# A change to a kernel

A Trainium2 kernel in Tile for eight cores. Each change is traced through the code before it is run; then its result is given, and at the end why.

## The inputs

From the reference program:

~~~python
kernel_name = 'mk_seq_postln_d1_jaxref_r8_38d937'
~~~

The reference program's inputs, by name, type and shape, before any split over the cores:

~~~text
L0_attn_u: bfloat16 [4, 1024, 128]
L0_attn_W_in: bfloat16 [256, 128]
L0_attn_log_lambda: bfloat16 [256]
L0_attn_W_out: bfloat16 [128, 256]
L0_attn_D: bfloat16 [128]
L0_ffn_ln1_w: bfloat16 [128]
L0_ffn_ln2_w: bfloat16 [128]
L0_ffn_Wq: bfloat16 [128, 128]
L0_ffn_bq: bfloat16 [128]
L0_ffn_Wk: bfloat16 [128, 32]
L0_ffn_bk: bfloat16 [32]
L0_ffn_Wv: bfloat16 [128, 32]
L0_ffn_bv: bfloat16 [32]
L0_ffn_qn_w: bfloat16 [8]
L0_ffn_kn_w: bfloat16 [8]
L0_ffn_Wg: bfloat16 [8, 8]
L0_ffn_bg: bfloat16 [8]
L0_ffn_Wo: bfloat16 [128, 128]
L0_ffn_bo: bfloat16 [128]
L0_ffn_Wr: bfloat16 [128, 8]
L0_ffn_br: bfloat16 [8]
L0_ffn_W1: bfloat16 [8, 128, 512]
L0_ffn_b1: bfloat16 [8, 512]
L0_ffn_W2: bfloat16 [8, 256, 128]
L0_ffn_b2: bfloat16 [8, 128]
~~~

## The kernel

This version passes the check below.

~~~python
import numpy as np
import ml_dtypes
import concourse.bass as bass
from concourse import mybir
BF = mybir.dt.bfloat16
F32 = mybir.dt.float32
I32 = mybir.dt.int32
ACTF = mybir.ActivationFunctionType
ALU = mybir.AluOpType
P = 128
NEG = -1.0e30
FILL = 368
LIM = 60.0
LIM_BITS = int(np.float32((LIM / 8.0 ** 0.5) ** 0.5).view(np.int32))
def input_shard_spec():
    return {"L0_attn_u": (("core_a", "core_b"), None, None)}
def _tables():
    inv_freq = 1.0 / 10000.0 ** (np.arange(0, 8, 2, dtype=np.float64) / 8.0)
    rope = np.zeros((2, P, 4, 2, 3, 8), np.float32)
    p = np.arange(P)
    for par in range(2):
        for c in range(4):
            toks = [256 * c + 2 * p + par]
            for b in range(2):
                toks.append(128 * (2 * c + b) + 2 * (p % 64) + np.where(p < 64, par, 1 - par))
            for h in range(3):
                f = toks[h][:, None] * inv_freq[None, :]
                rope[par, :, c, 0, h, :] = np.concatenate([np.cos(f), np.cos(f)], 1)
                rope[par, :, c, 1, h, :] = np.concatenate([-np.sin(f), np.sin(f)], 1)
    causal = np.zeros((2, P, P), np.float32)
    for par in range(2):
        keys = 2 * (p % 64) + np.where(p < 64, par, 1 - par)
        causal[par] = np.where(keys[None, :] <= 2 * (p[:, None] % 64) + par, 0.0, NEG)
    bdmask = (p[:, None] // 8 == p[None, :] // 8).astype(np.float32)
    rep = (np.arange(8)[:, None] == p[None, :] % 8).astype(np.float32)
    keep = np.where(causal[:, 0:64] == 0.0, 3.0e38, 0.0).transpose(0, 2, 1)
    return rope, causal, keep, bdmask, rep
def kernel(tc, ins, outs):
    nc = tc.nc
    bf = ml_dtypes.bfloat16
    rope_np, causal_np, keep_np, bd_np, rep_np = _tables()
    rk_np = np.concatenate([rope_np.reshape(2, P, 192), causal_np, keep_np], 2)
    rope_d = nc.inline_tensor(rk_np.astype(bf), "rope_c")
    bd_d = nc.inline_tensor(bd_np.astype(bf), "bd_c")
    rep_d = nc.inline_tensor(rep_np.astype(bf), "rep_c")
    u, W_in, ll, W_out, D = (ins["L0_attn_" + n] for n in ("u", "W_in", "log_lambda", "W_out", "D"))
    (ln1_w, ln2_w, Wq, bq, Wk, bk, Wv, bv, qn_w, kn_w, Wg, bg, Wo, bo, Wr, br, W1, b1, W2, b2) = (
        ins["L0_ffn_" + n]
        for n in "ln1_w ln2_w Wq bq Wk bk Wv bv qn_w kn_w Wg bg Wo bo Wr br W1 b1 W2 b2".split()
    )
    out = outs[0]
    E_ = mybir.EngineType
    V, S, G, T = nc.vector, nc.scalar, nc.gpsimd, nc.tensor
    def col(ap):
        return ap[:].unsqueeze(1)
    def row(ap, n=P):
        return ap[:].partition_broadcast(n)
    with (
        tc.sbuf_pool(name="const", bufs=1) as cp,
        tc.sbuf_pool(name="work", bufs=2) as wp,
        tc.sbuf_pool(name="pt", bufs=4) as pp,
        tc.psum_pool(name="ps_s", bufs=2) as ps_s,
        tc.psum_pool(name="ps_a", bufs=1) as ps_a,
        tc.psum_pool(name="ps_m", bufs=3) as ps_m,
    ):
        def mm(o, l, r, start=True, stop=True, **k):
            return T.matmul(o, l, r, start=start, stop=stop, skip_group_check=True, **k)
        def psm(shape, dt=F32):
            return ps_m.tile(shape, dt, name="psm", tag="psm")
        def ct(shape, dt, name):
            return cp.tile(shape, dt, name=name)
        u_nat = ct([P, 8, P], BF, "u_nat")
        uv = u[0].rearrange("(b p) d -> p b d", p=P)
        win_nat = ct([P, 2, P], BF, "win_nat")
        wout_nat = ct([P, P, 2], BF, "wout_nat")
        llt = ct([P, 2], BF, "llt")
        Dt = ct([P, 1], BF, "Dt")
        l1 = ct([P, 2], BF, "l1")
        wqkv_n = ct([P, 192], BF, "wqkv_n")
        bqkv = ct([P, 192], BF, "bqkv")
        wqk = ct([P, 2, 8], BF, "wqk")
        rk = ct([P, 384], BF, "rk")
        sm8 = ct([8, 12], BF, "sm8")
        eyeb = ct([P, P], BF, "eyeb")
        eye = ct([P, P], F32, "eye")
        onec = ct([P, 1], BF, "onec")
        epsc = ct([P, 3], F32, "epsc")
        qpd = ct([P, 4, 4, 128], BF, "qpd")
        kpd = ct([P, 8, 128], BF, "kpd")
        vaug = ct([P, 8, 4, 9], BF, "vaug")
        lam = ct([P, 2], F32, "lam")
        oml = ct([P, 2], F32, "oml")
        el = ct([P, 2], F32, "el")
        winT = ct([P, 256], BF, "winT")
        uT = ct([P, 4, 2, 64, 2], BF, "uT")
        xs = [ct([P, 4, 2, 64, 2], BF, f"xs{h}") for h in range(2)]
        KT = ct([P, 8, 4, P], BF, "KT")
        Q4 = ct([P, 4, 4, P], BF, "Q4")
        x1b = ct([P, 4, P], F32, "x1b")
        x1s = ct([P, 4, P], F32, "x1s")
        rope = ct([P, 4, 2, 24, 8], BF, "rope")
        w8 = ct([P, 8], F32, "w8")
        woc = ct([P, 2, P], BF, "woc")
        wot = ct([P, 2, P], F32, "wot")
        wom = ct([P, 2], F32, "wom")
        Df = ct([P, 2], F32, "Df")
        dc = ct([P, P], BF, "dc")
        l1f = ct([P, 2], F32, "l1f")
        wqkv = ct([P, 192], BF, "wqkv")
        rep = ct([8, P], BF, "rep")
        bdm = ct([P, P], BF, "bdm")
        bo_b = ct([P, P], BF, "bo_b")
        wo_n = ct([P, P], BF, "wo_n")
        wr_n = ct([P, 8], BF, "wr_n")
        br_b = ct([P, 8], BF, "br_b")
        w1 = ct([P, 8, 512], BF, "w1")
        w2 = ct([P, 8, 2, P], BF, "w2")
        b1p = ct([16, 512], BF, "b1p")
        b2p = ct([16, P], BF, "b2p")
        wmax = ct([1, 1], F32, "wmax")
        run = ct([P, 9], F32, "run")
        tri = ct([P, 2, P], F32, "tri")
        smax = ct([P, 4, 16], F32, "smax")
        wz = ct([P, 512], BF, "wz")
        wgr = ct([8, 16, 8], BF, "wgr")
        wgbd = ct([P, P], BF, "wgbd")
        bgn = ct([P, 1], F32, "bgn")
        wrf = ct([P, 8], F32, "wrf")
        gather = [ct([P, 8, P], BF, f"gather{c}") for c in range(4)]
        mine = [ct([P, P], BF, f"mine{c}") for c in range(4)]
        rkv = rk[:, 0:192].rearrange("p (c t h d) -> p c t h d", c=4, t=2, h=3)
        kpv = kpd[:].rearrange("p b (g r) -> p b g r", g=4)
        qpv = qpd[:].rearrange("p c j (g r) -> p c (j g) r", g=4)
        spar = nc.gpsimd.partition_id() % 2
        tpar = nc.tensor.partition_id() % 2
        tpar = nc.tensor.snap(tpar)
        toth = nc.tensor.snap(1 - tpar)
        def half(t, c, sel):
            return t[:, c, :, :, bass.ds(sel, 1)]
        def loads():
            D_ = nc.sync.dma_start
            D_(out=u_nat[:, 0:2, :], in_=uv[:, 0:2, :])
            nc.scalar.dma_start(out=wqk[:, 1, :], in_=row(kn_w))
            D_(out=wqk[:, 0, :], in_=row(qn_w))
            nc.scalar.dma_start(out=llt[:], in_=ll[:].rearrange("(p h) -> p h", h=2))
            D_(out=win_nat[:], in_=W_in[:, :].rearrange("(p h) d -> p h d", h=2))
            S.preload_act_table_set("natural_log_exp_and_others")
            D_(out=wout_nat[:], in_=W_out[:, :].rearrange("d (p h) -> d p h", h=2))
            nc.gpsimd.dma_start(
                out=rk[:], in_=rope_d[bass.ds(spar, 1), :, :].rearrange("o p a -> (o p) a"),
            )
            G.memset(qpd[:, 2:4], 0.0)
            D_(out=Dt[:], in_=col(D))
            D_(out=u_nat[:, 2:4, :], in_=uv[:, 2:4, :])
            D_(out=wqkv_n[:, 0:128], in_=Wq[:, :])
            D_(out=wqkv_n[:, 128:160], in_=Wk[:, :])
            D_(out=wqkv_n[:, 160:192], in_=Wv[:, :])
            D_(out=l1[:, 0:1], in_=col(ln1_w))
            D_(out=u_nat[:, 4:6, :], in_=uv[:, 4:6, :])
            D_(out=bqkv[:, 0:128], in_=row(bq))
            D_(out=bqkv[:, 128:160], in_=row(bk))
            D_(out=bqkv[:, 160:192], in_=row(bv))
            D_(out=u_nat[:, 6:8, :], in_=uv[:, 6:8, :])
            D_(out=sm8[:, 2:3], in_=col(bg))
            D_(out=sm8[:, 3:11], in_=Wg[:, :])
            D_(out=rep[:], in_=rep_d[:, :])
            D_(out=bdm[:], in_=bd_d[:, :])
            D_(out=l1[:, 1:2], in_=col(ln2_w))
            D_(out=bo_b[:], in_=row(bo))
            D_(out=wo_n[:], in_=Wo[:, :])
            D_(out=wr_n[:], in_=Wr[:, :])
            D_(out=br_b[:], in_=row(br))
            D_(out=w1[:], in_=W1[:, :, :].rearrange("e d f -> d e f"))
            D_(out=w2[:], in_=W2[:, :, :].rearrange("e (h f) d -> f e h d", h=2))
            D_(out=b1p[0:8, :], in_=b1[:, :])
            D_(out=b2p[8:16, :], in_=b2[:, :])
        def expand_rope(c):
            for t in range(2):
                wr_ = wp.tile([P, 1, 8], F32, name="wr_")
                G.tensor_tensor(wr_[:, 0, :], rkv[:, c, t, 0, :], w8[:], ALU.mult)
                G.tensor_copy(rope[:, c, t, 0:16, :], wr_[:].to_broadcast([P, 16, 8]))
            for t in range(2):
                G.tensor_copy(
                    rope[:, c, t, 16:24, :].rearrange("p (b g) d -> p b g d", b=2),
                    rkv[:, c, t, 1:3, :].unsqueeze(2).to_broadcast([P, 2, 4, 8]),
                )
        heads = {}
        def head_in(c):
            pt = psm([P, 1024], BF)
            for b in range(2):
                T.transpose(pt[:, 128 * b : 128 * b + 128], u_nat[:, 2 * c + b, :], eyeb[:])
            S.activation(uT[:, c].rearrange("p a b c -> p (a b c)"), pt[:, 0:256], ACTF.Copy)
        def head_proj(c):
            heads[c] = up = ps_s.tile([P, 2, 256], F32, name="hd", tag="sps")
            for h in range(2):
                mm(up[:, h, :], winT[:, 128 * h : 128 * h + 128], uT[:, c].rearrange("p a b c -> p (a b c)"))
        def head_out(c):
            up = cp.tile([P, 2, 256], F32, name=f"up{c}")
            S.activation(up[:], heads[c][:], ACTF.Copy)
            heads[c] = up
        def scan(c, h):
            up = heads[c]
            init = 0.0 if c == 0 else xs[h][:, c - 1, 1, 63, 1:2]
            V.tensor_tensor_scan(
                xs[h][:, c].rearrange("p a b c -> p (a b c)"),
                lam[:, h : h + 1].to_broadcast([P, 256]),
                up[:, h, :], init, ALU.mult, ALU.add,
            )
        def prep(c, lite=False):
            yield 0
            zc = psm([P, 512])
            zcv = zc[:, 0:256].rearrange("p (b s i) -> p b s i", b=2, s=2)
            sels = ((0, tpar), (1, toth))
            for s_, sel in sels:
                mm(zcv[:, :, s_, :], dc[:], half(uT, c, sel), start=(s_ == 0), stop=False)
                mm(zcv[:, :, s_, :], eyeb[:], half(uT, c, sel), start=False, stop=False)
            for h in range(2):
                for s_, sel in sels:
                    mm(zcv[:, :, s_, :], woc[:, h, :], half(xs[h], c, sel), start=False, stop=(h == 1))
            yield 1
            z32 = wp.tile([P, 2, 2, 64], F32, name="z32")
            zv = z32[:].rearrange("p a b c -> p (a b c)")
            if c < 2:
                S.activation(zv, zc[:, 0:256], ACTF.Copy)
            else:
                V.tensor_copy(zv, zc[:, 0:256])
            yield 0
            zof = wp.tile([P, 2, 64], F32, name="zof")
            zcb = wp.tile([P, 3, 2, 64], BF, name="zcb")
            zcv2 = zcb[:].rearrange("p k b i -> p k (b i)")
            zsq = wp.tile([P, 3, 2, 64], BF, name="zsq")
            zsv = zsq[:].rearrange("p k b i -> p k (b i)")
            V.tensor_copy(zcb[:, 0:2].rearrange("p k b i -> p (k b i)"), zv)
            if c < 2:
                S.activation(zsq[:, 0:2].rearrange("p k b i -> p (k b i)"), zv, ACTF.Square)
            else:
                V.tensor_tensor(zsq[:, 0:2].rearrange("p k b i -> p (k b i)"), zv, zv, ALU.mult)
            V.tensor_copy(zcb[:, 2], zcb[:, 0:2, 0, :])
            V.tensor_copy(zsq[:, 2], zsq[:, 0:2, 0, :])
            G.tensor_copy(zof[:], z32[:, :, 0, :])
            yield 1
            qk = zc
            st = zc[:, 256:259]
            zo = zc[:, 260:388]
            for b in range(2):
                mm(st[:, b : b + 1], zsv[:, b], onec[:])
            for b in range(2):
                o = qk[:, 128:256].rearrange("p (t b n) -> p b t n", t=2, b=2)[:, b]
                mm(o, zcv2[:, b], wqkv[:, 128:192].rearrange("p (t n) -> p t n", t=2))
            mm(qk[:, 0:128], zcv2[:, 2], wqkv[:, 0:128])
            mm(st[:, 2:3], zsv[:, 2], onec[:])
            if c >= 2 and not lite:
                T.transpose(zo, zof[:].rearrange("p b i -> p (b i)"), eye[:])
            yield 1
            vv = wp.tile([P, 4], F32, name="vv")
            S.activation(vv[:, 0:3], st, ACTF.Ln, scale=1.0 + 1e-6, bias=epsc[:, 0:1])
            av = wp.tile([P, 4], F32, name="av")
            S.activation(av[:, 0:3], vv[:, 0:3], ACTF.Exp, scale=-0.5)
            S.activation(vv[:, 3:4], st[:, 2:3], ACTF.Ln, bias=epsc[:, 1:2])
            S.activation(av[:, 3:4], vv[:, 3:4], ACTF.Exp, scale=-0.5)
            yield 1
            yield 2
            X = wp.tile([P, 192], BF, name="X")
            V.scalar_tensor_tensor(X[:, 0:128], qk[:, 0:128], av[:, 2:3], bqkv[:, 0:128], ALU.mult, ALU.add)
            for b in range(2):
                V.scalar_tensor_tensor(
                    X[:, 128 + 32 * b : 160 + 32 * b], qk[:, 128 + 32 * b : 160 + 32 * b], av[:, b : b + 1],
                    bqkv[:, 128:160], ALU.mult, ALU.add,
                )
            sq = wp.tile([P, 192], BF, name="sq")
            V.tensor_tensor(sq[:], X[:], X[:], ALU.mult)
            t1 = wp.tile([P, 192], BF, name="t1")
            V.tensor_tensor(t1[:], X[:], rope[:, c, 0].rearrange("p h d -> p (h d)"), ALU.mult)
            ss = wp.tile([P, 24], F32, name="ss")
            V.tensor_reduce(ss[:], sq[:].rearrange("p (h d) -> p h d", d=8), mybir.AxisListType.X, ALU.add)
            for b in range(2):
                V.scalar_tensor_tensor(
                    vaug[:, 2 * c + b, :, 0:8],
                    qk[:, 192 + 32 * b : 224 + 32 * b].rearrange("p (g d) -> p g d", d=8), av[:, b : b + 1],
                    bqkv[:, 160:192].rearrange("p (g d) -> p g d", d=8), ALU.mult, ALU.add,
                )
            yield 1
            if c < 2 and not lite:
                T.transpose(zo, zof[:].rearrange("p b i -> p (b i)"), eye[:])
            t2 = wp.tile([P, 192], BF, name="t2")
            t2v = t2[:].rearrange("p (h a d) -> p h a d", a=2, d=4)
            Xv = X[:].rearrange("p (h a d) -> p h a d", a=2, d=4)
            rv = rope[:, c, 1].rearrange("p h (a d) -> p h a d", a=2)
            for a in range(2):
                V.tensor_tensor(t2v[:, :, a, :], Xv[:, :, 1 - a, :], rv[:, :, a, :], ALU.mult)
            V.tensor_tensor(t1[:], t1[:], t2[:], ALU.add)
            yield 1
            yield 2
            S.activation(ss[:], ss[:], ACTF.Ln, scale=1.0 / 8, bias=epsc[:, 2:3])
            rr = wp.tile([P, 24], F32, name="rr")
            S.activation(rr[:], ss[:], ACTF.Exp, scale=-0.5)
            yield 1
            yield 2
            V.tensor_tensor(
                kpv[:, 2 * c : 2 * c + 2, :, 0:8],
                t1[:, 128:192].rearrange("p (b g d) -> p b g d", b=2, d=8),
                rr[:, 16:24].rearrange("p (b g) -> p b g", b=2).unsqueeze(3).to_broadcast([P, 2, 4, 8]),
                ALU.mult,
            )
            V.tensor_tensor(
                qpd[:, c].rearrange("p j (g r) -> p j g r", g=4)[:, :, :, 0:8],
                t1[:, 0:128].rearrange("p (g j d) -> p j g d", j=4, d=8),
                rr[:, 0:16].rearrange("p (g j) -> p j g", j=4).unsqueeze(3).to_broadcast([P, 4, 4, 8]),
                ALU.mult,
            )
            if c and not lite:
                V.tensor_scalar(x1s[:, c, :], zo, av[:, 3:4], None, ALU.mult)
            yield 1
            tk = psm([P, 1024], BF)
            if c == 0:
                tq = ps_s.tile([P, 2, 512], F32, name="tq", tag="sps")[:, 0, :].bitcast(BF)
            elif c == 1:
                tq = psm([P, 1024], BF)
            else:
                tq = tk[:, 256:768]
            for b in range(2):
                T.transpose(tk[:, 128 * b : 128 * b + 128], kpd[:, 2 * c + b, :], eyeb[:])
            for j in range(4):
                T.transpose(tq[:, 128 * j : 128 * j + 128], qpd[:, c, j, :], eyeb[:])
            yield 1
            def keys(g):
                r = slice(32 * g, 32 * g + 32)
                o, i = KT[r, 2 * c : 2 * c + 2, g, :], tk[r, 0:256].rearrange("p (b k) -> p b k", b=2)
                if c == 0 and g < 2:
                    S.activation(o, i, ACTF.Copy)
                else:
                    V.tensor_copy(o, i)
            keys(0)
            keys(1)
            if c == 1:
                S.activation(Q4[:, c].rearrange("p j q -> p (j q)"), tq[:, 0:512], ACTF.Copy)
            else:
                V.tensor_copy(Q4[:, c].rearrange("p j q -> p (j q)"), tq[:, 0:512])
            keys(2)
            keys(3)
            if c == 0 and not lite:
                V.tensor_scalar(x1s[:, c, :], zo, av[:, 3:4], None, ALU.mult)
            yield 1
        units = [(c, kb, gp) for c in range(4) for kb in range(2 * c + 2) for gp in range(2)]
        accs, prs, Os, spss = {}, {}, {}, {}
        busy = []
        def late(i):
            c, kb, gp = units[i]
            return kb >= 2 * c and (0 < c < 3)
        def score(i):
            c, kb, gp = units[i]
            q0 = 64 if kb == 2 * c + 1 else 0
            sps = spss[i] = ps_s.tile([P, 2, 4, P], F32, name="sps", tag="sps")
            for gi in range(2):
                mm(sps[:, gi, :, q0:128], KT[:, kb, 2 * gp + gi, :], Q4[:, c, :, q0:128], stop=kb < 2 * c or late(i))
                if kb >= 2 * c and not late(i):
                    mm(sps[:, gi, :, q0 : q0 + 64], rk[:, 192:320],
                       eyeb[:, 0:64].unsqueeze(1).to_broadcast([P, 4, 64]), start=False)
        def score_bound():
            V.tensor_reduce(wmax[:], wqk[0:1].rearrange("p a b -> p (a b)"), mybir.AxisListType.X, ALU.max,
                            apply_absolute_value=True)
        def big_scores():
            v = nc.values_load(wmax[:].bitcast(I32), engines=[E_.PE, E_.Activation, E_.DVE, E_.Pool])
            return v > LIM_BITS
        def row_max(c):
            for j in range(4):
                for b in range(c + 1):
                    t = ps_s.tile([P, 2, 4, P], F32, name="smx", tag="sps")
                    for k in range(2):
                        mm(t[:, k], Q4[:, c, j, :], KT[:, 2 * b + k, :, :])
                    if b == c:
                        V.tensor_tensor(t[:], t[:], tri[:].unsqueeze(2).to_broadcast([P, 2, 4, P]), ALU.add)
                    V.tensor_reduce(
                        smax[:, b, 4 * j : 4 * j + 4], t[:].rearrange("p b g k -> p g b k"), mybir.AxisListType.XY, ALU.max,
                    )
            V.tensor_reduce(
                qpv[:, c, :, 8], smax[:, 0 : c + 1, :].rearrange("p b h -> p h b"), mybir.AxisListType.X, ALU.max, negate=True,
            )
        def expo(i):
            c, kb, gp = units[i]
            q0 = 64 if kb == 2 * c + 1 else 0
            sps = spss.pop(i)
            pr = prs[i] = pp.tile([P, 2, 4, P], BF, name="pr")
            S.activation(
                pr[:].rearrange("p a j q -> p (a j) q")[:, :, q0:128],
                sps[:].rearrange("p a j q -> p (a j) q")[:, :, q0:128],
                ACTF.Exp,
            )
            if late(i):
                dq = pr[:].rearrange("p a j q -> p (a j) q")[:, :, q0 : q0 + 64]
                G.tensor_tensor(dq.bitcast(mybir.dt.int16), dq.bitcast(mybir.dt.int16),
                                rk[:, 320:384].bitcast(mybir.dt.int16).unsqueeze(1).to_broadcast([P, 8, 64]), ALU.min)
        def fill(c, k=1):
            for _ in range(k):
                mm(accs[c][:, 144 : 144 + FILL], eyeb[:], wz[:, 0:FILL], start=False, stop=False)
        def weigh(i):
            c, kb, gp = units[i]
            q0 = 64 if kb == 2 * c + 1 else 0
            pr = prs.pop(i)
            if c not in accs:
                accs[c] = ps_a.tile([P, 512], F32, name="acc", tag="acc")
            acc = accs[c][:, 0:144].rearrange("p (h d) -> p h d", d=9)
            last = kb == 2 * c + 1
            for gi in range(2):
                g = 2 * gp + gi
                for j in range(4):
                    mm(
                        acc[q0:128, 4 * g + j, :], pr[:, gi, j, q0:128], vaug[:, kb, g, :],
                        start=(kb == 0 and g == 0 and j == 0), stop=last,
                    )
            if busy:
                busy.clear()
            elif not (last and (gp == 1 or c == 3)):
                fill(c)
            if last and gp == 1:
                rden = wp.tile([P, 16], F32, name="rden")
                V.reciprocal(rden[:], acc[:, :, 8])
                O = Os[c] = wp.tile([P, 16, 8], BF, name="O")
                V.tensor_tensor(O[:], acc[:, :, 0:8], rden[:].unsqueeze(2).to_broadcast([P, 16, 8]), ALU.mult)
        def post(c):
            O = Os.pop(c)
            tail = c == 3
            def idle(k):
                if tail:
                    fill(3, k)
            pa = psm([P, 512])
            oT_ = pa[:, 0:64].bitcast(BF)
            T.transpose(oT_, O[:].rearrange("p h d -> p (h d)"), eyeb[:])
            G.tensor_tensor(x1b[:, c, :], x1s[:, c, :], bo_b[:], ALU.add)
            yield 1
            OT = wp.tile([P, P], BF, name="OT")
            V.tensor_copy(OT[:], oT_)
            yield 1
            gp_ = pa[:, 128:256]
            mm(gp_, wgbd[:], OT[:])
            xT = ps_s.tile([P, 512], F32, name="xT", tag="sps")[:, 0:128] if tail else pa[:, 0:128]
            if tail:
                mm(xT, x1b[:, c, :], eye[:], start=True, stop=False)
            idle(5)
            yield 1
            tg = wp.tile([P, P], F32, name="tg")
            S.activation(tg[:], gp_, ACTF.Exp, bias=bgn[:], scale=-1.0)
            yield 0 if tail else 1
            S.activation(tg[:], tg[:], ACTF.Ln, bias=1.0)
            yield 0
            S.activation(tg[:], tg[:], ACTF.Exp, scale=-1.0)
            yield 1
            if tail:
                yield 2
            og = wp.tile([P, P], BF, name="og")
            V.tensor_tensor(og[:], tg[:], OT[:], ALU.mult)
            yield 1
            if not tail:
                mm(xT, x1b[:, c, :], eye[:], start=True, stop=False)
            mm(xT, wo_n[:], og[:], start=False, stop=True)
            ao = pa[:, 256:384]
            mm(ao, og[:], wo_n[:])
            idle(2)
            yield 1
            xTf = wp.tile([P, P], F32, name="xTf")
            S.activation(xTf[:], xT, ACTF.Copy)
            x2 = wp.tile([P, P], F32, name="x2")
            V.tensor_tensor(x2[:], ao, x1b[:, c, :], ALU.add)
            junk = wp.tile([P, P], F32, name="junk")
            ms = wp.tile([P, 1], F32, name="ms")
            V.tensor_tensor_reduce(
                out=junk[:], in0=x2[:], in1=x2[:], op0=ALU.mult, op1=ALU.add, scale=1.0 / P, scalar=1e-6,
                accum_out=ms[:],
            )
            yield 1
            yield 2
            xTb = wp.tile([P, P], BF, name="xTb")
            V.tensor_scalar(xTb[:], xTf[:], l1f[:, 1:2], None, ALU.mult)
            lg = pa[:, 384:392]
            mm(lg, xTf[:], wrf[:])
            idle(5)
            r2 = wp.tile([P, 1], F32, name="r2")
            lm = wp.tile([P, 1], F32, name="lm")
            s2 = wp.tile([P, 1], F32, name="s2")
            S.activation(lm[:], ms[:], ACTF.Ln)
            S.activation(r2[:], lm[:], ACTF.Exp, scale=-0.5)
            S.activation(s2[:], lm[:], ACTF.Exp, scale=0.5)
            x12 = wp.tile([P, P], F32, name="x12")
            G.tensor_tensor(x12[:], x1s[:, c, :], x2[:], ALU.add)
            yield 1
            yield 2
            lgs = wp.tile([P, 8], F32, name="lgs")
            V.scalar_tensor_tensor(lgs[:], lg, r2[:], br_b[:], ALU.mult, ALU.add)
            V.tensor_tensor_scan(run[:, 1:9], lgs[:], lgs[:], run[:, 0:1], ALU.max, ALU.max)
            top = wp.tile([P, 2, 9], F32, name="top")
            V.tensor_scalar(top[:, 1, :], run[:], run[:, 8:9], r2[:], ALU.is_ge, ALU.mult)
            V.tensor_scalar(top[:, 0, :], run[:], run[:, 8:9], None, ALU.is_ge)
            oh = wp.tile([P, 16], BF, name="oh")
            V.tensor_tensor(oh[:].rearrange("p (a e) -> p a e", a=2), top[:, :, 1:9], top[:, :, 0:8], ALU.subtract)
            yield 1
            mk = wp.tile([P, 8, P], BF, name="mk")
            hm = wp.tile([P, 8, P], BF, name="hm")
            mb = [None, None]
            def mask(i):
                t = ps_s.tile([P, 2, 4, P], F32, name="mbs", tag="sps")[:, 0] if tail else psm([P, 4, P])[:]
                mb[i] = t
                for e in range(4):
                    k = 8 + 4 * i + e
                    mm(mb[i][:, e, :], oh[:, k : k + 1].to_broadcast([P, P]), eyeb[:])
            def mask_out(i):
                if i == 0 or tail:
                    S.activation(mk[:, 4 * i : 4 * i + 4, :], mb[i], ACTF.Copy)
                else:
                    V.tensor_copy(mk[:, 4 * i : 4 * i + 4, :], mb[i])
            def mask_in(i):
                for e in ((0, 2), (2, 4)) if tail and i == 0 else ((0, 4),):
                    r = slice(4 * i + e[0], 4 * i + e[1])
                    V.tensor_tensor(
                        hm[:, r, :], mb[i][:, e[0] : e[1], :] if tail else mk[:, r, :],
                        xTb[:].unsqueeze(1).to_broadcast([P, e[1] - e[0], P]), ALU.mult,
                    )
            yield 2
            yield 2
            mask(0)
            oT = pa[:, 400:464].bitcast(BF)
            if tail:
                mask(1)
            T.transpose(oT[0:16, :], oh[:], eyeb[:])
            ohT = wp.tile([16, P], BF, name="ohT")
            if tail:
                yield 0
                mask_in(0)
                mask_in(1)
                mask_out(0)
                mask_out(1)
                V.tensor_copy(ohT[:], oT[0:16, :])
            else:
                yield 1
                mask_out(0)
                V.tensor_copy(ohT[:], oT[0:16, :])
                yield 1
                mask(1)
                yield 1
                mask_in(0)
                mask_out(1)
                mask_in(1)
            yield 1
            uu = psm([P, 4, P])
            def up_(e):
                busy.append(0)
                for f in range(4):
                    mm(uu[:, f, :], w1[:, e, 128 * f : 128 * f + 128], hm[:, e, :],
                       start=(e == 0 and f == 0), stop=False)
            for e in range(8):
                up_(e)
                if e < 7:
                    yield 1
            for f in (2, 3, 0, 1):
                mm(uu[:, f, :], b1p[:, 128 * f : 128 * f + 128], ohT[:], start=False, stop=True)
            yy = pa[:, 0:128]
            mm(yy, ohT[:], b2p[:], start=True, stop=False)
            yield 0
            idle(6)
            yield 1
            tt = wp.tile([P, 2, P], F32, name="tt")
            parts = (0, 1) if tail else (slice(0, 2),)
            for h in parts:
                S.activation(tt[:, h], uu[:, 2:4][:, h], ACTF.Exp, scale=-1.0)
            yield 0
            for h in parts:
                S.activation(tt[:, h], tt[:, h], ACTF.Ln, bias=1.0)
            yield 0
            for h in parts:
                S.activation(tt[:, h], tt[:, h], ACTF.Exp, scale=-1.0)
            yield 1
            yield 2
            yield 2
            act = wp.tile([P, 2, P], BF, name="act")
            if not tail:
                V.tensor_tensor(act[:], tt[:], uu[:, 0:2, :], ALU.mult)
            else:
                V.tensor_tensor(act[:, 0], tt[:, 0], uu[:, 0, :], ALU.mult)
            yield 0
            am = wp.tile([P, 2, 8, P], BF, name="am")
            def am_(h, a=0, b=8):
                V.tensor_tensor(
                    am[:, h, a:b], mk[:, a:b], act[:, h, :].unsqueeze(1).to_broadcast([P, b - a, P]), ALU.mult
                )
            def down(h):
                busy.append(0)
                for e in range(8):
                    mm(yy, am[:, h, e, :], w2[:, e, h, :], start=False, stop=(h == 1 and e == 7))
            if c < 2:
                am_(0)
                yield 1
                yield 2
                am_(1)
                down(0)
                yield 1
                yield 2
            else:
                am_(0, 0, 4)
                yield 0
                am_(0, 4, 8)
                yield 0
                if tail:
                    V.tensor_tensor(act[:, 1], tt[:, 1], uu[:, 1, :], ALU.mult)
                am_(1, 0, 4)
                if not tail:
                    yield 0
                    down(0)
                    yield 0
                am_(1, 4, 8)
                yield 0
                if tail:
                    down(0)
            down(1)
            yield 1
            yield 2
            z2 = wp.tile([P, P], F32, name="z2")
            V.scalar_tensor_tensor(z2[:], yy, s2[:], x12[:], ALU.mult, ALU.add)
            yield 0
            bs = wp.tile([P, 6], F32, name="bs")
            V.bn_stats(bs[:], z2[:])
            yield 0
            mv = wp.tile([P, 2], F32, name="mv")
            V.bn_aggr(mv[:], bs[:])
            yield 1
            yield 2
            rf = wp.tile([P, 1], F32, name="rf")
            S.activation(rf[:], mv[:, 1:2], ACTF.Ln, bias=epsc[:, 1:2])
            S.activation(rf[:], rf[:], ACTF.Exp, scale=-0.5)
            if c == 2:
                nm = wp.tile([P, 2], F32, name="nm")
                G.tensor_scalar(nm[:, 0:1], mv[:, 0:1], -1.0, None, ALU.mult)
                S.activation(nm[:, 1:2], nm[:, 0:1], ACTF.Copy, scale=rf[:])
                S.activation(mine[c][:], z2[:], ACTF.Identity, scale=rf[:], bias=nm[:, 1:2])
            else:
                yield 1
                yield 2
                V.tensor_scalar(mine[c][:], z2[:], mv[:, 0:1], rf[:], ALU.subtract, ALU.mult)
            send(c)
        ov = out[:, :, :].rearrange("b (c p s) d -> c p b (s d)", c=4, s=2)
        def send(c):
            with tc.collective(replica_groups=[list(range(8))], shared_outs=[gather[c][:]], sems=1) as cc:
                (recv,) = cc.sems
                inc = cc.remote_dma_broadcast_einops(gather[c][:], mine[c][:], remote_sem=recv, repeat="R p f -> S p R f")
                cc.wait_inc(recv, inc, acquire=[gather[c][:]])
            nc.sync.dma_start(out=ov[c], in_=gather[c][:].rearrange("p (b s) d -> p b (s d)", s=2))
        def late_weights():
            V.tensor_copy(wgr[:], sm8[:, 3:11].unsqueeze(1).to_broadcast([8, 16, 8]))
            V.tensor_copy(l1f[:, 1:2], l1[:, 1:2])
            V.tensor_scalar(wrf[:], wr_n[:], l1f[:, 1:2], None, ALU.mult)
            yield
            pt = psm([P, 512])
            mm(pt[:, 0:128], rep[:], wgr[:].rearrange("p a b -> p (a b)"))
            mm(pt[:, 128:129], rep[:], sm8[:, 2:3])
            yield
            V.tensor_tensor(wgbd[:], pt[:, 0:128], bdm[:], ALU.mult)
            V.tensor_scalar(bgn[:], pt[:, 128:129], -1.0, None, ALU.mult)
            yield
        def warm(k):
            t = psm([P, 512])
            for _ in range(k):
                mm(t[:], eyeb[:], wz[:])
        def step(g, n=1):
            for _ in range(n):
                while next(g, 1) == 2:
                    pass
        def advance(g):
            while next(g, 1) == 0:
                pass
        def first():
            pt = psm([P, 1024], BF)
            for h in range(2):
                T.transpose(pt[:, 128 * h : 128 * h + 128], win_nat[:, h, :], eyeb[:])
            V.tensor_copy(winT[:], pt[:, 0:256])
            S.activation(el[:], llt[:], ACTF.Exp, scale=-1.0)
            S.activation(
                KT[:, 0:4].rearrange("p b g k -> p b (g k)"), wz[:].unsqueeze(1).to_broadcast([P, 4, 512]), ACTF.Copy,
            )
            V.tensor_scalar_add(el[:], el[:], 1.0)
            V.reciprocal(lam[:], el[:])
            V.tensor_scalar(oml[:], lam[:], -1.0, 1.0, ALU.mult, ALU.add)
            head_proj(0)
            pt = psm([P, 1024], BF)
            for h in range(2):
                T.transpose(pt[:, 128 * h : 128 * h + 128], wout_nat[:, :, h], eyeb[:])
            for h in range(2):
                S.activation(wot[:, h, :], pt[:, 128 * h : 128 * h + 128], ACTF.Copy, scale=oml[:, h : h + 1],
                             accum_out=wom[:, h : h + 1])
            scan(0, 0)
            V.tensor_copy(Df[:, 0:1], Dt[:])
            V.tensor_scalar(Df[:, 1:2], Dt[:], 1.0 / P, 1.0 / P, ALU.mult, ALU.add)
            V.tensor_scalar(dc[:], eye[:], Df[:, 0:1], Df[:, 1:2], ALU.mult, ALU.subtract)
            scan(0, 1)
            V.tensor_scalar(wom[:], wom[:], 1.0 / P, None, ALU.mult)
            for h in range(2):
                V.tensor_scalar(woc[:, h, :], wot[:, h, :], wom[:, h : h + 1], None, ALU.subtract)
        def ones():
            G.memset(kpv[:, :, :, 8], 1.0)
            G.memset(vaug[:, :, :, 8], 1.0)
        def w8_():
            G.tensor_tensor(w8[:], wqk[:, 0, :], wqk[:, 1, :], ALU.mult)
            G.tensor_scalar(w8[:], w8[:], 8.0 ** -0.5, None, ALU.mult)
        def wqkv_():
            V.tensor_copy(l1f[:, 0:1], l1[:, 0:1])
            V.tensor_scalar(wqkv[:], wqkv_n[:], l1f[:, 0:1], None, ALU.mult)
        def take_max():
            first()
            ones()
            w8_()
            wqkv_()
            G.memset(KT[:, 4:8], 0.0)
            G.memset(tri[:], 0.0)
            G.memset(tri[0:64, 1, :], NEG)
            for b in range(2):
                r = slice(64 * b, 64 * b + 64)
                G.tensor_copy(tri[r, b, :], rk[r, 192:320])
            for c in range(4):
                if c:
                    head_in(c)
                    head_proj(c)
                    for h in range(2):
                        scan(c, h)
                expand_rope(c)
                for _ in prep(c, lite=True):
                    pass
                row_max(c)
        with tc.manual_schedule(engines={E_.PE, E_.Activation, E_.DVE, E_.Pool}):
            W = (2, 1, 2, 2, 2)
            V.memset(eyeb[:], 0.0)
            G.affine_select(eyeb[:], eyeb[:], pattern=[[-1, P]], compare_op=ALU.not_equal, fill=1.0, base=0,
                            channel_multiplier=1)
            V.memset(onec[:], 1.0 / P)
            for k, e in enumerate((1e-11, 1e-5, 1e-6)):
                V.memset(epsc[:, k : k + 1], e)
            V.memset(run[:, 0:1], -3.0e38)
            V.memset(wz[:], 0.0)
            V.memset(b1p[:], 0.0)
            V.memset(b2p[:], 0.0)
            loads()
            V.tensor_copy(eye[:], eyeb[:])
            V.memset(kpd[:], 0.0)
            V.memset(qpd[:, 0:2], 0.0)
            score_bound()
            head_in(0)
            big = big_scores()
            with tc.If(big):
                take_max()
            first()
            head_in(1)
            warm(2)
            head_proj(1)
            ones()
            w8_()
            expand_rope(0)
            pr_ = [prep(c) for c in range(4)]
            p0, p1 = pr_[0], pr_[1]
            head_in(2)
            step(p0, 2)
            wqkv_()
            scan(1, 0)
            step(p0, 2)
            head_proj(2)
            expand_rope(1)
            step(p0)
            head_out(2)
            step(p0)
            scan(1, 1)
            head_in(3)
            step(p1, 3)
            scan(2, 0)
            step(p0)
            step(p1)
            head_proj(3)
            step(p0, 2)
            step(p1, 2)
            step(p0)
            step(p0)
            step(p0)
            head_out(3)
            G.memset(KT[:, 4:8], 0.0)
            expand_rope(2)
            expand_rope(3)
            n = len(units)
            lw = late_weights()
            gens = [(3, pr_[2]), (6, pr_[3])]
            scans = {0: (2, 1), 2: (3, 0), 3: (3, 1)}
            begin = {0: 6, 1: 14, 2: 26}
            score(0)
            for i in range(n):
                c = units[i][0]
                short = c in (1, 2) and units[i][1] == 2 * c + 1
                live = [g for t, g in gens if i >= t]
                if i >= n - 2:
                    live = []
                expo(i)
                if i + 1 < n:
                    if units[i + 1][0] != c:
                        step(pr_[c + 1], 40)
                    score(i + 1)
                if i < 4:
                    step(p1, 2)
                for g in live:
                    advance(g)
                if i >= 2:
                    weigh(i - 2)
                    k = units[i - 2][0]
                    if k != units[i - 1][0]:
                        gens.append((begin[k], post(k)))
                if i < 4:
                    step(p1)
                if i in scans:
                    scan(*scans[i])
                if 3 <= i < 6:
                    next(lw)
                for g in () if short else live:
                    advance(g)
            weigh(n - 2)
            weigh(n - 1)
            p2, p3 = gens[-1][1], post(3)
            for q, k in (
                (p2, 1), (p3, 1), (p2, 2), (p3, 2),
                (p3, 1), (p2, 1), (p3, 1), (p2, 1), (p3, 1), (p2, 1),
                (p3, 1), (p2, 1), (p3, 3), (p2, 1), (p3, 1),
                (p2, 2), (p3, 1), (p2, 1), (p3, 1), (p2, 1), (p3, 8), (p2, 1),
                (p3, 4), (p2, 2), (p3, 1), (p2, 2), (p3, 20),
            ):
                step(q, k)
~~~

## The check

Each version is built for the chip and then run in the instruction-level simulator with its race detector on. The run must end, and the outputs must be finite and agree with the reference within bounds. A version can fail by a data race, a semaphore race, a deadlock, NaN or inf, wrong values, a read of memory that it has not written, or a refusal by the build. The simulator fills memory that was never written with NaN and refuses most reads of bytes that still belong to an earlier tile. Tile gives a tile its slot at its first write; tiles of one tag take their slots in the order in which the code first writes them, while other ready work may be reordered; a deadlock over slots is found when the kernel is built.

## Change 1, to the kernel above

~~~diff
--- before.py
+++ after.py
@@ -780,7 +780,7 @@
             expand_rope(3)
             n = len(units)
             lw = late_weights()
-            gens = [(3, pr_[2]), (6, pr_[3])]
+            gens = [(3, pr_[2]), (7, pr_[3])]
             scans = {0: (2, 1), 2: (3, 0), 3: (3, 1)}
             begin = {0: 6, 1: 14, 2: 26}
             score(0)
@@ -797,7 +797,7 @@
                     score(i + 1)
                 if i < 4:
                     step(p1, 2)
-                for g in live:
+                for g in () if short else live:
                     advance(g)
                 if i >= 2:
                     weigh(i - 2)
@@ -810,7 +810,7 @@
                     scan(*scans[i])
                 if 3 <= i < 6:
                     next(lw)
-                for g in () if short else live:
+                for g in live:
                     advance(g)
             weigh(n - 2)
             weigh(n - 1)
~~~

### Trace

1. Diff, in order.
 - `gens` gives `pr_[3]` a start of 7 instead of 6. This touches tags `psm` (tiles `zc`, `tk`), the `wp` tags of `prep`, and `KT`, `Q4`, `vaug`, `kpd`, `qpd`, `x1s` at c=3.
 - The advance loop before `weigh(i - 2)` is now empty when `short`.
 - The advance loop after `weigh` now always runs.
 No shape, index or operand changes.

2. Trips: c=0 owns units 0–3, c=1 4–11, c=2 12–23, c=3 24–39. `short` needs kb == 2c+1 with c in (1,2), so it holds at i=10, 11, 22 and 23. Each of those trips still makes one advance, now after `weigh`. All counts are therefore kept, apart from `pr_[3]` starting one trip later.

3. Is `prep(2)` disturbed? `advance` stops on a 1 or a 2. Its stops run two per trip: `zc` written at i=3, `X` at i=5, `x1s` in i=8's first loop, `tk` in the second, `KT`/`Q4` copies at i=9. It is over before i=10, so it keeps its old places.

4. Does `prep(3)` deliver in time? Its stops are i=7: 1,2; 8: 3,4; 9: 5,6; 10: 7; 11: 8; 12: 9,10; 13: 11,12; 14: 13 and the end. Its first matmuls read `half(xs[h], c, sel)`, which `scan(3, 0)` at i=2 and `scan(3, 1)` at i=3 write. `expand_rope(3)` precedes the loop. `score(24)`, issued at i=23, is the first use of `Q4[:, 3]`, nine trips after its copy. `step(pr_[c + 1], 40)` at i=23 then finds an exhausted generator, and `next(g, 1)` returns 1. Closed.

5. Can three `psm` slots deadlock? A fourth first write is fatal only if the release hangs on the stalled write, or on work queued behind it or behind something that needs it.
 - i=3–5: `zc2`, then the `late_weights` tile, written at i=4 and read at i=5.
 - i=6: `zc2` and `pa0`. i=7: `zc2`, `zc3`, `pa0`, exactly three.
 - i=8, first loop: `V.tensor_scalar(x1s[:, c, :], zo, ...)` is the last use of `zc2`. Second loop: `tk2` takes that slot.
 - i=13, first loop: last read of `zc3`; second: `tk3`, beside `pa0`.

6. New crowding at i=14: `tk3` is still unread when the trip starts, while `post(0)` reaches `mask(0)` and `post(1)` writes its `pa`. The list order is `pr_[2]`, `pr_[3]`, `post(0)`, `post(1)`, so the first loop issues `keys(0)`…`keys(3)` and the `Q4` copy before the mask matmuls. `tk3` can then be released by VectorE work depending only on earlier transposes. Live: `pa0`, mask, `pa1`. Three fit.

7. At i=21 `post(1)` writes its mask with `pa0`, `uu0` and `pa1` held, a fourth tile. Its release is `V.tensor_tensor(act[:], tt[:], uu[:, 0:2, :], ...)`, issued in i=21's second loop. That instruction needs only `tt` from ScalarE and `uu` matmuls issued earlier. VectorE has nothing ahead of it that needs the stalled mask, because `mask_out(0)` and the `ohT` copy come after it in the same loop. TensorE pauses and resumes.

8. Short trips 22 and 23: `post(0)` passes a bare yield, then `am_(1)` and `down(0)`; `post(1)` does `mask(1)`, then its reads. Live at i=22 are `pa0`, `pa1` and one mask. At i=24 `post(1)` writes `uu`; at i=26 `post(2)` writes its `pa` after `z2` at i=25 has read `pa0`. Three again.

9. Do the moved advances upset `busy`? `down(0)` at i=23 now follows `weigh(21)`, so it suppresses the `fill` of a different `weigh`. `fill` multiplies the zeroed `wz` into columns 144–511 of the accumulator with `start=False`; attention uses columns 0–143. The Trainium skill says a matmul without `first_mm` adds or overwrites only its own columns, so no sum changes.

10. Other tags: `work` has two slots. `prep(1)` is flushed at i=3, so only `prep(2)` and `prep(3)` share `z32`, `av`, `X`. `post(0)` ends at i=27, after its last `x12` read at i=25, long before `post(2)` writes its own. `ps_a` changes owner inside `weigh`, after `rden` and `O` are issued.

11. Tail: `post(2)` starts at 26, past every short trip, and makes 24 advances up to i=37 as before. `gens[-1]` is still `post(2)`, so the closing step list meets the same state and the sends keep their order.

12. Riskiest new access: the `post(0)` and `post(1)` writes to `psm` at i=14 beside `tk3`, closed by `keys` and the `Q4` copy coming first in list order. No fault is left standing; the forecast is a pass.

Verdict before the run: it passes the check (chance of passing: 94 in 100).

### Result

The version passed the check.

## Why change 1 passed

A near version deadlocked:

~~~text
concourse.bass_interp.DeadlockException: Deadlock detected!
Tile psm_1596 (needed by I-1597, InstMatmult from kernel.py::67) is waiting for a slot of tag 'psm' (without tag= or offset=, a tile's tag is its name) of pool 'ps_m' (bufs=3); all of that tag's slots are held by psm_1159, psm_1397, psm_1469.
If the tiles on a line above must be live at the same time, raise bufs= for their tag or give some of them another tag.
Core 0, ins I-1598, InstMatmult from kernel.py::67 deadlocked waiting for instruction I-1597, InstMatmult from kernel.py::67 to start in instruction I-1598
[cut]
~~~

From that version to this one:

~~~diff
--- before.py
+++ after.py
@@ -781,5 +781,5 @@
             n = len(units)
             lw = late_weights()
-            gens = [(3, pr_[2]), (6, pr_[3])]
+            gens = [(3, pr_[2]), (7, pr_[3])]
             scans = {0: (2, 1), 2: (3, 0), 3: (3, 1)}
             begin = {0: 6, 1: 14, 2: 26}
@@ -811,5 +811,5 @@
                 if 3 <= i < 6:
                     next(lw)
-                for g in () if short else live:
+                for g in live:
                     advance(g)
             weigh(n - 2)
~~~

The tightest place is i=21. `post(1)` writes `mask(0)` to tag `psm` while `post(0)` holds `pa` and `uu` and `post(1)` its own `pa`: four tiles for three slots. TensorE stalls until `uu` is last read by `V.tensor_tensor(act[:], tt[:], uu[:, 0:2, :], ALU.mult)`. That is `post(0)`'s 30th advance, issued in the second loop of i=21. `post(0)` precedes `post(1)` in `gens`, so it is queued on VectorE before `V.tensor_copy(ohT[:], oT[0:16, :])`, which needs a transpose behind the stalled mask. The order holds because `for g in live:` keeps one advance at i=10 and i=11: `post(0)` has 14 done when `post(1)` starts at i=14.

The near version skipped both loops on short trips, so only 12 were done. At i=21 `post(0)` made advances 27 and 28; `act` was due at i=24, behind `post(1)`'s `ohT` copy. The mask waited for `uu`, `uu` for `act`, `act` for the copy, the copy for the transpose. `psm_1596` is that mask, and the three holders are the two `pa` tiles and `uu`: counting one number for each tile and each instruction in the code's order, as `psm_1596` followed by I-1597 shows, `uu` comes 72 after `post(1)`'s `pa` (1397 to 1469) and the mask 127 after `uu` (1469 to 1596). The start of 6 or 7 leaves `prep(3)` at the same place in both versions from i=12. The rule comes from the code's order, `bufs=3` and the message.

On a chip. No chip run of this version is shown, and a pass in the simulator leaves that open.

The trace in hindsight. The forecast was right. Step 7 decided it: four tiles at i=21, with `act` queued before the `ohT` copy. Its count holds, as do the advance tables of steps 3 to 6 and 8. Step 10, "prep(1) is flushed at i=3", is false: its last work, the `KT` and `Q4` copies, is issued at i=1 and the generator ends at i=2, so the i=3 call finds it exhausted. Step 12 ranks only new accesses and is not false: `tk3` at i=14 is new, and three slots suffice there once it is read. The four tiles at i=21, the place that the near version's message fits, stand in the same order in the kernel before the change, which also made one advance on each short trip. The result settles the slot doubts of steps 5 to 8.

To carry over. When a change drops or moves advances of interleaved generators sharing a slot tag, recount each generator's position at every first write past the slot count. Check that the releasing read is queued before any instruction on its engine that needs the stalled write.
